# A change to a kernel

A Trainium2 kernel in raw Bass. Each change is traced through the code before it is run; then its result is given, and at the end why.

## The inputs

From the reference program:

~~~python
kernel_name = 'mk_adj_ffn_d2_adj_r2_f9a2c1'
~~~

The reference program's inputs, by name, type and shape:

~~~text
x: float32 [1354, 256]
adj: float32 [1354, 1354]
L0_gnn_weight: float32 [256, 256]
L0_gnn_bias: float32 [256]
L0_ffn_gate_w: float32 [8, 256]
L0_ffn_w1: float32 [8, 256, 128]
L0_ffn_b1: float32 [8, 128]
L0_ffn_w2: float32 [8, 128, 256]
L0_ffn_b2: float32 [8, 256]
L0_ffn_sw1: float32 [256, 256]
L0_ffn_sb1: float32 [256]
L0_ffn_sw2: float32 [256, 256]
L0_ffn_sb2: float32 [256]
L1_gnn_W: float32 [256, 256]
L1_ffn_Wq: float32 [256, 256]
L1_ffn_bq: float32 [256]
L1_ffn_Wk: float32 [256, 256]
L1_ffn_bk: float32 [256]
L1_ffn_Wv: float32 [256, 256]
L1_ffn_bv: float32 [256]
L1_ffn_Wo: float32 [256, 256]
L1_ffn_bo: float32 [256]
L1_ffn_g1: float32 [256]
L1_ffn_beta1: float32 [256]
L1_ffn_g2: float32 [256]
L1_ffn_beta2: float32 [256]
L1_ffn_Wg: float32 [256, 8]
L1_ffn_bg: float32 [8]
L1_ffn_W1: float32 [8, 256, 1024]
L1_ffn_b1: float32 [8, 1024]
L1_ffn_W2: float32 [8, 1024, 256]
L1_ffn_b2: float32 [8, 256]
~~~

## The kernel

This version passes the check below. Parts that the changes do not touch are left out, as marked.

~~~python
import numpy as np
import concourse.bass as bass
from concourse import mybir
from contextlib import ExitStack
F32 = mybir.dt.float32
F32R = mybir.dt.float32r
BF16 = mybir.dt.bfloat16
I32 = mybir.dt.int32
U32 = mybir.dt.uint32
ALU = mybir.AluOpType
ACT = mybir.ActivationFunctionType
AX = mybir.AxisListType
P = 128
R = 1354
D = 256
H2 = D // P
T = (R + P - 1) // P
LAST = R - (T - 1) * P
NC = 3
CW = 452
RW = NC * CW
G = (T + 1) // 2
E0, F0, S0 = 8, 128, 256
HEADS, DH = 8, 32
PAIRS = HEADS // 2
KA = 3 * DH
E1, HID = 8, 1024
FC = HID // P
SLOTS = (R + E1 * (P - 1)) // P
BLOB = 2 * H2 * HID + FC + D
NORM_EPS = 1e-8
LN_EPS = 1e-5
def rows(t):
    return P if t < T - 1 else LAST
def cols(t):
    return slice(t * P, t * P + rows(t))
def chunk(c):
    return slice(c * CW, (c + 1) * CW)
def build(nc, x, adjT, w_gnn, b_gnn, gate_wT, w1, b1T, w2, b2, sw1, sb1T, sw2, sb2, w_gnn1T,
          wq, bqT, wk, bkT, wv, bv, wo, bo, g1, beta1, g2, beta2, wg, bg, blob, out):
    ctx = ExitStack()
    with ctx:
        def sb(name, shape, dt=F32):
            return ctx.enter_context(nc.sbuf_tensor(name, shape, dt))
        def sem(name):
            return ctx.enter_context(nc.semaphore(name))
        ps = ctx.enter_context(nc.psum_tensor("ps", [P, 8, 512], F32))
        ident = sb("ident", [P, P])
        ones2 = sb("ones2", [P, 2])
        xt = sb("xt", [P, T, D])
        xn = sb("xn", [P, T, D])
        xT = sb("xT", [P, H2, RW])
        st = sb("st", [P, T, 6])
        mv = sb("mv", [P, T, 2])
        rstd = sb("rstd", [P, T])
        std = sb("std", [P, T])
        eps_s = sb("eps_s", [P, 1])
        w_gnn_s = sb("w_gnn_s", [P, H2, D])
        b_gnn_s = sb("b_gnn_s", [P, D])
        ht = sb("ht", [P, T, D])
        zero = sb("zero", [P, D])
        lg = sb("lg", [P, T, E0])
        top = sb("top", [P, T, 8])
        topi = sb("topi", [P, T, 8], U32)
        iota8 = sb("iota8", [P, E0])
        phase = ctx.enter_context(ExitStack())
        def sbp(name, shape, dt=F32):
            return phase.enter_context(nc.sbuf_tensor(name, shape, dt))
        adj = sbp("adj", [P, T, RW])
        hn = sbp("hn", [P, T, D])
        hT = sbp("hT", [P, H2, RW])
        sq = sbp("sq", [P, D])
        ss = sbp("ss", [P, T])
        norm = sbp("norm", [P, T])
        rnorm = sbp("rnorm", [P, T])
        NE = 2
        ex = sbp("ex", [P, NE, RW])
        ee = sbp("ee", [P, NE, RW])
        esum = sbp("esum", [P, RW])
        rden = sbp("rden", [P, T])
        EX = E0 + S0 // F0
        gate_s = sbp("gate_s", [P, H2, E0])
        w1_s = sbp("w1_s", [P, EX, H2, F0])
        w2_s = sbp("w2_s", [P, EX, D])
        b1_s = sbp("b1_s", [P, EX])
        b2_s = sbp("b2_s", [E0 + 1, D])
        mx = sbp("mx", [P, T])
        z = sbp("z", [P, T])
        topf = sbp("topf", [P, T, 2])
        pick = sbp("pick", [P, T, E0])
        comb = sbp("comb", [P, T, EX])
        combT = sbp("combT", [E0 + 1, RW])
        w_gnn1_s = sbp("w_gnn1_s", [P, H2, D])
        dg = sbp("dg", [P, T])
        dgs = sbp("dgs", [P, T])
        dscale = sbp("dscale", [P, T])
        phase.close()
        wq_s, wk_s, wv_s, wo_s = (sbp(f"w{n}_s", [P, H2, D]) for n in "qkvo")
        bq_s, bk_s = (sbp(f"b{n}_s", [P, H2]) for n in "qk")
        bv_s, bo_s, g1_s, beta1_s = (sbp(f"{n}_s", [P, D]) for n in ("bv", "bo", "g1", "beta1"))
# ... lines 101 to 103 left out
        NA = 3
# ... lines 105 to 107 left out
        NPT = 2
# ... lines 109 to 120 left out
        before = sbp("before", [P, P], BF16)
# ... lines 122 to 138 left out
        NW = 4
        TL = 3
# ... lines 141 to 146 left out
        xs_d = nc.dram_tensor("xs_scratch", [SLOTS * P, D], F32).ap()
        ys_d = nc.dram_tensor("ys_scratch", [SLOTS * P, D], F32).ap()
# ... lines 149 to 151 left out
        s_pad = sem("pads_cleared")
# ... lines 153 to 156 left out
        turn_turned, turn_even, turn_odd = (sem(f"transposes_{s}") for s in ("turned", "even_copied", "odd_copied"))
        class LN:
            def __init__(self, n):
                self.n, self.tiles = n, n * T
            def wait_tile(self, eng, t):
                eng.wait_ge(ln_done, self.tiles + t + 1)
        class Turn:
            def __init__(self, n):
                self.n, self.groups, self.half = n, n * G, n * G // 2
            def wait_group(self, eng, g):
                eng.wait_ge(turn_even, self.half + g // 2 + 1)
                if g:
                    eng.wait_ge(turn_odd, self.half + (g + 1) // 2)
        ln0 = LN(0)
        tx = Turn(0)
        s_h = sem("h_projected")
        s_hc = sem("h_copied")
        s_ss = sem("h_squares_summed")
        s_nm = sem("h_norm_ready")
        s_rn = sem("h_norm_inverted")
        s_hn = sem("h_normalised")
        th = Turn(1)
        s_sim = sem("sim_ready")
        s_exp = sem("sim_exp_ready")
        s_e = sem("edge_weights_ready")
        s_agg = sem("aggregated")
        s_es = sem("edge_sums_added")
        s_den = sem("denominators_ready")
        s_rd = sem("denominators_inverted")
        s_x1 = sem("x1_ready")
        ln1 = LN(1)
        tx1 = Turn(2)
        s_w0 = sem("layer0_expert_weights_loaded")
        s_init = sem("stage_b_constants_ready")
        s_lg = sem("gate_logits_ready")
# ... lines 192 to 197 left out
        s_up = sem("expert_up_ready")
        s_hid = sem("expert_hidden_ready")
        s_dn = sem("expert_down_ready")
        s_x2 = sem("x2_parts_added")
        ln2 = LN(2)
        s_self = sem("self_loops_added")
        s_dg = sem("diagonal_ready")
# ... lines 205 to 207 left out
        s_ga = sem("graph_product_even_copied")
        s_gv = sem("graph_product_odd_copied")
        s_t1 = sem("temp_ready")
        s_ts = sem("temp_scaled")
        s_p2 = sem("second_product_ready")
        s_rl = sem("second_product_rectified")
        s_x3 = sem("x3_ready")
        s_aw = sem("attention_weights_loaded")
        s_c3 = sem("stage_d_constants_ready")
        ln3 = LN(3)
        tx3 = Turn(3)
        s_dup = sem("pad_columns_doubled")
        s_pr = sem("projection_ready")
        s_pb = sem("projection_biased")
# ... lines 222 to 245 left out
        s_ew = sem("moe_small_weights_loaded")
        s_c4 = sem("stage_e_constants_ready")
        s_zd = sem("slots_zeroed")
        tx4 = Turn(4)
        s_l1 = sem("moe_logits_ready")
        s_k = sem("dispatch_steps")
        s_k2 = sem("best_expert_steps")
# ... lines 253 to 273 left out
        def ln_std(act, s, eps=LN_EPS):
            act.wait_ge(ln_mean, s.tiles + T)
            act.activation(std[:], mv[:, :, 1], ACT.Sqrt, bias=eps_s[:]).then_inc(ln_dev, 1)
        def ln_steps(v, s, src, dst, before=None):
            for t in range(T + 1):
                if t < T:
                    if before:
                        before(t)
                    v.bn_stats(st[:, t, :], src[:, t, :]).then_inc(ln_stats, 1)
                if t:
                    v.wait_ge(ln_stats, s.tiles + t)
                    v.bn_aggr(mv[:, t - 1, :], st[:, t - 1, :]).then_inc(ln_mean, 1)
            v.wait_ge(ln_dev, s.n + 1)
            v.reciprocal(rstd[:], std[:]).then_inc(ln_inv, 1)
            v.wait_ge(ln_inv, s.n + 1)
            for t in range(T):
                v.tensor_scalar(dst[:, t, :], src[:, t, :], mv[:, t, 0:1], rstd[:, t:t + 1],
                                ALU.subtract, ALU.mult).then_inc(ln_done, 1)
        def turn_pe(pe, s, src, ready, banks, before=0, after=None):
            for g in range(G):
                pe.wait_ge(ready, before + min(2 * g + 2, T))
                if g >= len(banks):
                    s.wait_group(pe, g - len(banks))
                b = ps[:, banks[g % len(banks)], :].rearrange("p (k c) -> p k c", k=H2)
                for t in range(2 * g, min(2 * g + 2, T)):
                    for k in range(H2):
                        m = pe.transpose(b[:, k, (t - 2 * g) * P:(t - 2 * g) * P + rows(t)],
                                         src[0:rows(t), t, k * P:(k + 1) * P], ident[0:rows(t), 0:rows(t)])
                m.then_inc(turn_turned, 1)
                if after:
                    after(g)
        def turn_copy(eng, s, dst, banks, odd):
            for g in range(odd, G, 2):
                n = sum(rows(t) for t in range(2 * g, min(2 * g + 2, T)))
                eng.wait_ge(turn_turned, s.groups + g + 1)
                b = ps[:, banks[g % len(banks)], :].rearrange("p (k c) -> p k c", k=H2)
                o = dst[:, :, 2 * g * P:2 * g * P + n]
                if odd:
                    eng.tensor_copy(o, b[:, :, 0:n]).then_inc(turn_odd, 1)
                else:
                    eng.activation(o, b[:, :, 0:n], ACT.Copy).then_inc(turn_even, 1)
        def group(g):
            return range(2 * g, min(2 * g + 2, T))
        def gshape(ap, g):
            return ap.rearrange("p (t d) -> p t d", t=2)[0:rows(2 * g), 0:len(group(g)), :]
        def project(pe, src, wait_group, w, done, banks, freed, per=2):
            for g in range(G):
                wait_group(pe, g)
                if g >= len(banks):
                    pe.wait_ge(freed, per * (g - len(banks) + 1))
                for t in group(g):
                    for k in range(H2):
                        m = pe.matmul(half(banks[g % len(banks)], t)[0:rows(t), :], src[:, k, cols(t)], w[:, k, :],
                                      start=(k == 0), stop=(k == H2 - 1))
                m.then_inc(done, 1)
        def half(bank, t):
            return ps[:, bank, (t % 2) * D:(t % 2 + 1) * D]
        STEPS = PAIRS * NC * T
        HALVES = 2 * (NC * T - 4)
        def max_item(q):
            p, r = q // (2 * NC * T), q % (2 * NC * T)
            return [(2 * T * (p + 1) + k // 2, k % 2) for k in range(4 * T) if p + 1 < PAIRS and k * HALVES // (4 * T) == r]
# ... lines 336 to 378 left out
            v.wait_ge(s_comb, 1)
        @block.sync
        def _(sp):
            sp.wait_ge(s_pad, 4)
            sp.dma_start(xt[:, 0:T - 1, :], x[0:(T - 1) * P, :].rearrange("(t p) d -> p t d", p=P)).then_inc(s_x, 16)
            sp.dma_start(xt[0:LAST, T - 1, :], x[(T - 1) * P:R, :]).then_inc(s_x, 16)
            sp.dma_start(w_gnn_s[:], w_gnn.rearrange("(k p) o -> p k o", p=P)).then_inc(s_wgnn, 16)
# ... lines 386 to 460 left out
        def _(pool):
            pool.memset(xt[:, T - 1, :], 0.0).then_inc(s_pad, 1)
            pool.memset(xT[:, :, R:RW], 0.0).then_inc(s_pad, 1)
            pool.memset(hT[:, :, R:RW], 0.0).then_inc(s_pad, 1)
            pool.memset(adj[:, :, R:RW], 0.0).then_inc(s_pad, 1)
            pool.memset(ht[:, T - 1, :], 0.0).then_inc(s_pad, 1)
            pool.memset(ss[:, :], 0.0).then_inc(s_pad, 1)
            pool.memset(ones2[:], 1.0).then_inc(s_pad, 1)
            pool.memset(eps_s[:], LN_EPS).then_inc(s_pad, 1)
            pool.memset(lg[:, T - 1, :], 0.0).then_inc(s_init, 1)
            pool.memset(comb[:, :, E0:EX], 1.0).then_inc(s_init, 1)
            pool.memset(combT[:], 1.0).then_inc(s_init, 1)
            pool.memset(dg[:], 1.0).then_inc(s_init, 1)
            pool.iota(iota8[:], [[1, E0]], base=0, channel_multiplier=0, allow_small_or_imprecise_dtypes=True).then_inc(s_init, 1)
            pool.memset(zero[:], 0.0).then_inc(s_c4, 1)
# ... lines 476 to 480 left out
            for t in range(T):
                ln0.wait_tile(pool, t)
                pool.tensor_tensor(xt[0:rows(t), t, :], xt[0:rows(t), t, :], b_gnn_s[0:rows(t), :], ALU.add).then_inc(s_xb, 1)
            for j in range(T - 1):
                pool.wait_ge(s_e, NC * (j + 1))
                if j == 0:
                    pool.tensor_copy(esum[:], ee[:, 0, :]).then_inc(s_es, 1)
                else:
                    pool.wait_ge(s_es, j)
                    pool.tensor_tensor(esum[:], esum[:], ee[:, j % NE, :], ALU.add).then_inc(s_es, 1)
            pool.wait_ge(s_e, NC * T)
            for t in range(T):
                a = adj[0:rows(t), t, cols(t)]
                pool.tensor_tensor(a, a, ident[0:rows(t), 0:rows(t)], ALU.add).then_inc(s_self, 1)
            pool.wait_ge(s_p2, 1)
            pool.wait_ge(s_rl, T)
            pool.memset(ones32[:], 1.0).then_inc(s_c3, 1)
            pool.wait_ge(s_c3, 1)
            pool.memset(aug[1][KA:KA + 1, :, :, :].bitcast(F32), 1.0).then_inc(s_c3, 1)
# ... lines 500 to 540 left out
        HB = (4, 5, 6, 7)
        SIMB = (6, 7)
        @block.tensor
        def _(pe):
# ... lines 545 to 549 left out
            def sim(j):
                for c in range(NC):
                    n = NC * j + c
                    if n >= 2:
                        pe.wait_ge(s_exp, n - 1)
                    else:
                        pe.wait_ge(s_ss, T)
                    for k in range(H2):
                        m = pe.matmul(ps[0:rows(j), SIMB[n % 2], 0:CW], hT[:, k, cols(j)], hT[:, k, chunk(c)],
                                      start=(k == 0), stop=(k == H2 - 1))
                    m.then_inc(s_sim, 1)
            th.wait_group(pe, G - 1)
            pe.wait_ge(s_pad, 8)
            sim(0)
            for j in range(T):
                if j + 1 < T:
                    sim(j + 1)
                pe.wait_ge(s_e, NC * (j + 1))
                for i in range(T):
                    m = pe.matmul(half(i // 2, i)[0:rows(i), :], ee[0:rows(j), j % NE, cols(i)], ht[0:rows(j), j, :],
                                  start=(j == 0 and i % 2 == 0), stop=(j == T - 1), skip_group_check=True)
                m.then_inc(s_agg, 1)
            pe.wait_ge(s_es, T - 1)
            pe.wait_ge(s_exp, NC * T)
# ... lines 574 to 578 left out
            turn_pe(pe, tx1, xn, ln_done, (0, 1, 2, 3), ln1.tiles)
            tx1.wait_group(pe, G - 1)
            pe.wait_ge(s_w0, 16 * (EX + 8))
            for t in range(T):
                for k in range(H2):
                    m = pe.matmul(ps[0:rows(t), 4, E0 * t:E0 * (t + 1)], xT[:, k, cols(t)], gate_s[:, k, :],
                                  start=(k == 0), stop=(k == H2 - 1))
            m.then_inc(s_lg, 1)
            def up(e):
                for c in range(NC):
                    if e:
                        pe.wait_ge(s_hid, NC * (e - 1) + c + 1)
                    for k in range(H2):
                        m = pe.matmul(ps[:, c, 0:CW], w1_s[:, e, k, :], xT[:, k, chunk(c)], start=(k == 0), stop=(k == H2 - 1))
                    m.then_inc(s_up, 1)
            def down(e):
                pe.wait_ge(s_hid, NC * (e + 1))
                for g in range(G):
                    n = G * e + g
                    if n >= 4:
                        pe.wait_ge(s_x2, T * ((n - 4) // G) + min(2 * ((n - 4) % G) + 2, T))
                    else:
                        pe.wait_ge(s_r, 1)
                    for t in group(g):
                        m = pe.matmul(half(4 + n % 4, t)[0:rows(t), :], ee[:, e % 2, cols(t)], w2_s[:, e, :],
                                      start=True, stop=(e < EX - 1))
                        if e == EX - 1:
                            m = pe.matmul(half(4 + n % 4, t)[0:rows(t), :], combT[:, cols(t)], b2_s[:], start=False, stop=True)
                    m.then_inc(s_dn, 1)
            up(0)
            for e in range(EX - 1):
                up(e + 1)
                down(e)
            pe.wait_ge(s_comb, 1)
            pe.wait_ge(s_hid, NC * EX)
            for t in range(T):
                m = pe.transpose(ps[0:E0, t // 4, t % 4 * P:t % 4 * P + rows(t)], comb[0:rows(t), t, 0:E0], ident[0:rows(t), 0:rows(t)])
            m.then_inc(s_ct, 1)
            pe.wait_ge(s_cc, NC)
            down(EX - 1)
            pe.wait_ge(s_self, T)
            for j in range(T):
                ln2.wait_tile(pe, j)
                for k in range(H2):
                    for c in range(NC):
                        m = pe.matmul(ps[:, NC * k + c, 0:CW], xn[0:rows(j), j, k * P:(k + 1) * P], adj[0:rows(j), j, chunk(c)],
                                      start=(j == 0), stop=(j == T - 1))
            m.then_inc(s_g, 1)
            def both_copied(eng, g):
                eng.wait_ge(s_ga, 1)
                eng.wait_ge(s_gv, 1)
            project(pe, hT, both_copied, w_gnn1_s, s_t1, (6, 7), s_ts)
            for j in range(T):
                pe.wait_ge(s_ts, j + 1)
                for i in range(T):
                    m = pe.matmul(half(i // 2, i)[0:rows(i), :], adj[0:rows(j), j, cols(i)], ht[0:rows(j), j, :],
                                  start=(j == 0 and i % 2 == 0), stop=(j == T - 1), skip_group_check=True)
            m.then_inc(s_p2, 1)
            turn_pe(pe, tx3, xn, ln_done, (6, 7), ln3.tiles)
            pe.wait_ge(s_aw, 16 * 10)
# ... lines 639 to 650 left out
            def rows2(i):
                return slice(i * P, min((i + 1) * P, RW))
# ... lines 653 to 709 left out
            def heads_ready(eng, g):
                eng.wait_ge(s_cx, NC * PAIRS)
# ... lines 712 to 769 left out
                slot_down(n)
        @block.scalar
        def _(act):
            act.wait_ge(s_pad, 8)
            ln_std(act, ln0)
            turn_copy(act, tx, xT, (0, 1, 2, 3), 0)
            for g in range(G):
# ... lines 777 to 783 left out
                                   accum_out=ss[0:rows(t), t:t + 1]).then_inc(s_ss, 1)
            act.wait_ge(s_ss, T)
            act.activation(norm[:], ss[:], ACT.Sqrt).then_inc(s_nm, 1)
            turn_copy(act, th, hT, (0, 1, 2, 3), 0)
            for j in range(T):
                for c in range(NC):
                    n = NC * j + c
                    act.wait_ge(s_sim, n + 1)
                    if j >= NE:
                        act.wait_ge(s_e, NC * (j - NE) + c + 1)
                    act.activation(ex[0:rows(j), j % NE, chunk(c)], ps[0:rows(j), SIMB[n % 2], 0:CW], ACT.Exp)\
                        .then_inc(s_exp, 1)
            ln_std(act, ln1)
            turn_copy(act, tx1, xT, (0, 1, 2, 3), 0)
            act.wait_ge(s_r, 3)
            act.activation(lg[:], lg[:], ACT.Exp).then_inc(s_er, 1)
            for e in range(EX):
                for c in range(NC):
                    act.wait_ge(s_up, NC * e + c + 1)
                    if e >= 2:
                        act.wait_ge(s_dn, G * (e - 1))
                    act.activation(ee[:, e % 2, chunk(c)], ps[:, c, 0:CW], ACT.Relu, bias=b1_s[:, e:e + 1]).then_inc(s_hid, 1)
            act.wait_ge(s_init, 5)
            act.wait_ge(s_ct, 1)
            for c in range(NC):
                n = min(512, R - 512 * c)
                act.activation(combT[0:E0, 512 * c:512 * c + n], ps[0:E0, c, 0:n], ACT.Copy).then_inc(s_cc, 1)
            act.wait_ge(s_dg, T)
            act.activation(dgs[:], dg[:], ACT.Sqrt).then_inc(s_dgs, 1)
            ln_std(act, ln2)
            act.wait_ge(s_g, 1)
            act.activation(hT[:, 0, :].rearrange("p (c w) -> p c w", c=NC), ps[:, 0:NC, 0:CW], ACT.Copy).then_inc(s_ga, 1)
            act.wait_ge(s_ds, 1)
            for t in range(T):
                act.wait_ge(s_t1, t // 2 + 1)
                act.activation(ht[0:rows(t), t, :], half(6 + t // 2 % 2, t)[0:rows(t), :], ACT.Copy,
                               scale=dscale[0:rows(t), t:t + 1]).then_inc(s_ts, 1)
            act.wait_ge(s_p2, 1)
            for t in range(T):
                act.activation(hn[0:rows(t), t, :], half(t // 2, t)[0:rows(t), :], ACT.Relu,
                               scale=dscale[0:rows(t), t:t + 1]).then_inc(s_rl, 1)
            ln_std(act, ln3)
            turn_copy(act, tx3, xT, (6, 7), 0)
# ... lines 827 to 862 left out
        def _(v):
# ... lines 864 to 870 left out
            v.wait_ge(s_rn, 2)
            for t in range(T):
                v.tensor_scalar(hn[:, t, :], ht[:, t, :], rnorm[:, t:t + 1], None, ALU.mult).then_inc(s_hn, 1)
            turn_copy(v, th, hT, (0, 1, 2, 3), 1)
            for j in range(T):
                if j < 3:
                    v.wait_ge(s_adj[j >= 2], 16 * (T - 2) if j >= 2 else 32)
# ... lines 878 to 881 left out
                    v.wait_ge(s_exp, NC * j + c + 1)
                    v.scalar_tensor_tensor(out=ee[0:rows(j), j % NE, chunk(c)], in0=adj[0:rows(j), j, chunk(c)], scalar=NORM_EPS,
                                           in1=ex[0:rows(j), j % NE, chunk(c)], op0=ALU.add, op1=ALU.mult).then_inc(s_e, 1)
            v.wait_ge(s_den, 1)
            d = ps[:, SIMB[0], 0:2 * T].rearrange("p (t a) -> p t a", a=2)
            v.reciprocal(rden[:, 0:T - 1], d[:, 0:T - 1, 0]).then_inc(s_rd, 1)
            v.reciprocal(rden[0:LAST, T - 1:T], d[0:LAST, T - 1, 0:1]).then_inc(s_rd, 1)
# ... lines 889 to 892 left out
                v.scalar_tensor_tensor(out=xt[0:rows(t), t, :], in0=half(t // 2, t)[0:rows(t), :], scalar=rden[0:rows(t), t:t + 1],
                                       in1=xt[0:rows(t), t, :], op0=ALU.mult, op1=ALU.add).then_inc(s_x1, 1)
            ln_steps(v, ln1, xt, xn, before=lambda t: v.wait_ge(s_x1, t + 1))
            turn_copy(v, tx1, xT, (0, 1, 2, 3), 1)
            route(v)
            for e in range(EX):
                for g in range(G):
                    v.wait_ge(s_dn, G * e + g + 1)
                    for t in group(g):
                        if e:
                            v.wait_ge(s_x2, T * (e - 1) + t + 1)
                        v.scalar_tensor_tensor(out=xt[0:rows(t), t, :], in0=half(4 + (G * e + g) % 4, t)[0:rows(t), :],
                                               scalar=comb[0:rows(t), t, e:e + 1], in1=xt[0:rows(t), t, :],
                                               op0=ALU.mult, op1=ALU.add).then_inc(s_x2, 1)
            v.wait_ge(s_self, T)
            for t in range(T):
                v.tensor_tensor_reduce(hn[0:rows(t), t, 0:rows(t)], adj[0:rows(t), t, cols(t)], ident[0:rows(t), 0:rows(t)],
                                       1.0, 0.0, ALU.mult, ALU.add, dg[0:rows(t), t:t + 1]).then_inc(s_dg, 1)
            ln_steps(v, ln2, xt, xn, before=lambda t: v.wait_ge(s_x2, T * (EX - 1) + t + 1))
            v.wait_ge(s_dgs, 1)
            v.reciprocal(dscale[:], dgs[:]).then_inc(s_ds, 1)
            v.wait_ge(s_g, 1)
            v.tensor_copy(hT[:, 1, :].rearrange("p (c w) -> p c w", c=NC), ps[:, NC:2 * NC, 0:CW]).then_inc(s_gv, 1)
            for t in range(T):
                v.wait_ge(s_rl, t + 1)
                v.tensor_tensor(xt[0:rows(t), t, :], xt[0:rows(t), t, :], hn[0:rows(t), t, :], ALU.add).then_inc(s_x3, 1)
            ln_steps(v, ln3, xt, xn, before=lambda t: v.wait_ge(s_x3, t + 1))
            turn_copy(v, tx3, xT, (6, 7), 1)
            v.wait_ge(turn_odd, tx3.half + G // 2)
# ... lines 922 to 950 left out
            NR = 4
# ... lines 952 to 1079 left out
def kernel(**inputs):
# ... lines 1081 to 1084 left out
    for name, a in layout({k: np.asarray(v) for k, v in inputs.items()}).items():
        arrays[f"in_{name}"] = a
        args.append(nc.dram_tensor(f"in_{name}", a.shape, mybir.dt.from_np(a.dtype), kind="ExternalInput").ap())
    args.append(nc.dram_tensor("out_x", (R, D), F32, kind="ExternalOutput").ap())
# ... lines 1089 to 1092 left out
~~~

## The check

Each version is built for the chip and then run in the instruction-level simulator with its race detector on. The run must end, and the outputs must be finite and agree with the reference within bounds. A version can fail by a data race, a semaphore race, a deadlock, NaN or inf, wrong values, a read of memory that it has not written, or a refusal by the build. The simulator fills memory that was never written with NaN and refuses most reads of bytes that still belong to an earlier tile.

## Change 1, to the kernel above

~~~diff
--- before.py
+++ after.py
@@ -44,20 +44,22 @@
             return ctx.enter_context(nc.sbuf_tensor(name, shape, dt))
         def sem(name):
             return ctx.enter_context(nc.semaphore(name))
+        def shared(home, name, shape):
+            with nc.sbuf_tensor(name, shape, F32) as plain:
+                pass
+            return plain, home.enter_context(nc.sbuf_tensor(f"{name}_r", shape, F32R))
         ps = ctx.enter_context(nc.psum_tensor("ps", [P, 8, 512], F32))
         ident = sb("ident", [P, P])
         ones2 = sb("ones2", [P, 2])
         xt = sb("xt", [P, T, D])
-        xn = sb("xn", [P, T, D])
+        xn, xn_r = shared(ctx, "xn", [P, T, D])
         xT = sb("xT", [P, H2, RW])
         st = sb("st", [P, T, 6])
         mv = sb("mv", [P, T, 2])
         rstd = sb("rstd", [P, T])
         std = sb("std", [P, T])
         eps_s = sb("eps_s", [P, 1])
-        w_gnn_s = sb("w_gnn_s", [P, H2, D])
-        b_gnn_s = sb("b_gnn_s", [P, D])
-        ht = sb("ht", [P, T, D])
+        ht, ht_r = shared(ctx, "ht", [P, T, D])
         zero = sb("zero", [P, D])
         lg = sb("lg", [P, T, E0])
         top = sb("top", [P, T, 8])
@@ -66,34 +68,48 @@
         phase = ctx.enter_context(ExitStack())
         def sbp(name, shape, dt=F32):
             return phase.enter_context(nc.sbuf_tensor(name, shape, dt))
-        adj = sbp("adj", [P, T, RW])
-        hn = sbp("hn", [P, T, D])
-        hT = sbp("hT", [P, H2, RW])
-        sq = sbp("sq", [P, D])
-        ss = sbp("ss", [P, T])
-        norm = sbp("norm", [P, T])
-        rnorm = sbp("rnorm", [P, T])
-        NE = 2
-        ex = sbp("ex", [P, NE, RW])
-        ee = sbp("ee", [P, NE, RW])
-        esum = sbp("esum", [P, RW])
-        rden = sbp("rden", [P, T])
-        EX = E0 + S0 // F0
-        gate_s = sbp("gate_s", [P, H2, E0])
-        w1_s = sbp("w1_s", [P, EX, H2, F0])
-        w2_s = sbp("w2_s", [P, EX, D])
-        b1_s = sbp("b1_s", [P, EX])
-        b2_s = sbp("b2_s", [E0 + 1, D])
-        mx = sbp("mx", [P, T])
-        z = sbp("z", [P, T])
-        topf = sbp("topf", [P, T, 2])
-        pick = sbp("pick", [P, T, E0])
-        comb = sbp("comb", [P, T, EX])
-        combT = sbp("combT", [E0 + 1, RW])
+        adj, adj_r = shared(phase, "adj", [P, T, RW])
         w_gnn1_s = sbp("w_gnn1_s", [P, H2, D])
         dg = sbp("dg", [P, T])
         dgs = sbp("dgs", [P, T])
         dscale = sbp("dscale", [P, T])
+        phase_ab = ctx.enter_context(ExitStack())
+        def sbab(name, shape, dt=F32):
+            return phase_ab.enter_context(nc.sbuf_tensor(name, shape, dt))
+        fT_hi = sbab("fT_hi", [P, H2, RW], F32R)
+        fT_lo = sbab("fT_lo", [P, H2, RW], F32R)
+        hn, hn_r = shared(phase_ab, "hn", [P, T, D])
+        EX = E0 + S0 // F0
+        w1_s, w1_lo = shared(phase_ab, "w1_s", [P, EX, H2, F0])
+        w2_s, w2_lo = shared(phase_ab, "w2_s", [P, EX, D])
+        ss = sbab("ss", [P, T])
+        norm = sbab("norm", [P, T])
+        rnorm = sbab("rnorm", [P, T])
+        NE = 2
+        ex, ex_r = shared(phase_ab, "ex", [P, NE, RW])
+        ee = sbab("ee", [P, NE, RW])
+        ee_hi = sbab("ee_hi", [P, NE, RW], F32R)
+        esum = sbab("esum", [P, RW])
+        rden = sbab("rden", [P, T])
+        w_gnn_s = sbab("w_gnn_s", [P, H2, D])
+        b_gnn_s = sbab("b_gnn_s", [P, D])
+        sq = sbab("sq", [P, D])
+        w1_hi = hn_r[:].rearrange("p t d -> p (t d)")[:, 0:EX * D].rearrange("p (e k f) -> p e k f", e=EX, k=H2)
+        w2_hi = ht_r[:, 0:EX, :]
+        gate_s, gate_lo = shared(phase_ab, "gate_s", [P, H2, E0])
+        gate_hi = sbab("gate_hi", [P, H2, E0], F32R)
+        b1_s = sbab("b1_s", [P, EX])
+        b2_s = sbab("b2_s", [E0 + 1, D])
+        mx = sbab("mx", [P, T])
+        z = sbab("z", [P, T])
+        topf = sbab("topf", [P, T, 2])
+        pick = sbab("pick", [P, T, E0])
+        comb = sbab("comb", [P, T, EX])
+        combT = esum
+        phase_ab.close()
+        adj_hi = sbp("adj_hi", [P, T, RW], F32R)
+        gT = sbp("gT", [P, H2, RW])
+        gy = sbp("gy", [P, T, D])
         phase.close()
         wq_s, wk_s, wv_s, wo_s = (sbp(f"w{n}_s", [P, H2, D]) for n in "qkvo")
         bq_s, bk_s = (sbp(f"b{n}_s", [P, H2]) for n in "qk")
@@ -161,31 +177,49 @@
             def wait_tile(self, eng, t):
                 eng.wait_ge(ln_done, self.tiles + t + 1)
         class Turn:
-            def __init__(self, n):
-                self.n, self.groups, self.half = n, n * G, n * G // 2
+            def __init__(self, n, plain):
+                self.groups, self.half = n * G, plain * G // 2
             def wait_group(self, eng, g):
                 eng.wait_ge(turn_even, self.half + g // 2 + 1)
                 if g:
                     eng.wait_ge(turn_odd, self.half + (g + 1) // 2)
+        class Split:
+            def __init__(self, n, m):
+                self.groups, self.m = n * G, m
+            def wait_group(self, eng, g):
+                eng.wait_ge(split_lo, self.m * G + g + 1)
+        split_hi, split_lo = (sem(f"transposes_{s}") for s in ("upper_part_copied", "low_part_ready"))
         ln0 = LN(0)
-        tx = Turn(0)
+        tx = Turn(0, 0)
         s_h = sem("h_projected")
         s_hc = sem("h_copied")
         s_ss = sem("h_squares_summed")
         s_nm = sem("h_norm_ready")
         s_rn = sem("h_norm_inverted")
         s_hn = sem("h_normalised")
-        th = Turn(1)
+        th = Split(1, 0)
         s_sim = sem("sim_ready")
         s_exp = sem("sim_exp_ready")
         s_e = sem("edge_weights_ready")
+        s_eh = sem("edge_weights_upper_ready")
+        s_el = sem("edge_weights_low_ready")
+        s_hh = sem("h_upper_ready")
+        s_hl = sem("h_low_ready")
+        s_ws = sem("layer0_weights_split")
+        s_hr = sem("hidden_upper_ready")
+        s_hd = sem("hidden_low_ready")
+        s_ah = sem("adj_upper_ready")
+        s_al = sem("adj_low_ready")
+        s_xh = sem("x2_upper_ready")
+        s_xl = sem("x2_low_ready")
+        s_tl = sem("temp_split")
         s_agg = sem("aggregated")
         s_es = sem("edge_sums_added")
         s_den = sem("denominators_ready")
         s_rd = sem("denominators_inverted")
         s_x1 = sem("x1_ready")
         ln1 = LN(1)
-        tx1 = Turn(2)
+        tx1 = Split(2, 1)
         s_w0 = sem("layer0_expert_weights_loaded")
         s_init = sem("stage_b_constants_ready")
         s_lg = sem("gate_logits_ready")
@@ -215,7 +249,7 @@
         s_aw = sem("attention_weights_loaded")
         s_c3 = sem("stage_d_constants_ready")
         ln3 = LN(3)
-        tx3 = Turn(3)
+        tx3 = Turn(3, 1)
         s_dup = sem("pad_columns_doubled")
         s_pr = sem("projection_ready")
         s_pb = sem("projection_biased")
@@ -246,7 +280,7 @@
         s_ew = sem("moe_small_weights_loaded")
         s_c4 = sem("stage_e_constants_ready")
         s_zd = sem("slots_zeroed")
-        tx4 = Turn(4)
+        tx4 = Turn(4, 2)
         s_l1 = sem("moe_logits_ready")
         s_k = sem("dispatch_steps")
         s_k2 = sem("best_expert_steps")
@@ -274,7 +308,7 @@
         def ln_std(act, s, eps=LN_EPS):
             act.wait_ge(ln_mean, s.tiles + T)
             act.activation(std[:], mv[:, :, 1], ACT.Sqrt, bias=eps_s[:]).then_inc(ln_dev, 1)
-        def ln_steps(v, s, src, dst, before=None):
+        def ln_steps(v, s, src, dst, before=None, after=None):
             for t in range(T + 1):
                 if t < T:
                     if before:
@@ -289,6 +323,8 @@
             for t in range(T):
                 v.tensor_scalar(dst[:, t, :], src[:, t, :], mv[:, t, 0:1], rstd[:, t:t + 1],
                                 ALU.subtract, ALU.mult).then_inc(ln_done, 1)
+                if after:
+                    after(t)
         def turn_pe(pe, s, src, ready, banks, before=0, after=None):
             for g in range(G):
                 pe.wait_ge(ready, before + min(2 * g + 2, T))
@@ -312,6 +348,21 @@
                     eng.tensor_copy(o, b[:, :, 0:n]).then_inc(turn_odd, 1)
                 else:
                     eng.activation(o, b[:, :, 0:n], ACT.Copy).then_inc(turn_even, 1)
+        def split_copy(eng, s, dst_hi, dst_lo, banks):
+            for g in range(G):
+                n = sum(rows(t) for t in range(2 * g, min(2 * g + 2, T)))
+                b = ps[:, banks[g % len(banks)], :].rearrange("p (k c) -> p k c", k=H2)[:, :, 0:n]
+                own = slice(2 * g * P, 2 * g * P + n)
+                if dst_lo is None:
+                    eng.wait_ge(turn_turned, s.groups + g + 1)
+                    eng.activation(dst_hi[:, :, own], b, ACT.Copy).then_inc(split_hi, 1)
+                else:
+                    eng.wait_ge(split_hi, s.m * G + g + 1)
+                    eng.tensor_tensor(dst_lo[:, :, own], b, dst_hi[:, :, own].bitcast(F32), ALU.subtract).then_inc(split_lo, 1)
+        def product3(pe, out, a, b, start, stop, skip=False):
+            for n, (p, q) in enumerate(((0, 0), (0, 1), (1, 0))):
+                m = pe.matmul(out, a[p], b[q], start=start and n == 0, stop=stop and n == 2, skip_group_check=skip)
+            return m
         def group(g):
             return range(2 * g, min(2 * g + 2, T))
         def gshape(ap, g):
@@ -379,7 +430,7 @@
             v.wait_ge(s_comb, 1)
         @block.sync
         def _(sp):
-            sp.wait_ge(s_pad, 4)
+            sp.wait_ge(s_pad, 5)
             sp.dma_start(xt[:, 0:T - 1, :], x[0:(T - 1) * P, :].rearrange("(t p) d -> p t d", p=P)).then_inc(s_x, 16)
             sp.dma_start(xt[0:LAST, T - 1, :], x[(T - 1) * P:R, :]).then_inc(s_x, 16)
             sp.dma_start(w_gnn_s[:], w_gnn.rearrange("(k p) o -> p k o", p=P)).then_inc(s_wgnn, 16)
@@ -461,15 +512,15 @@
         def _(pool):
             pool.memset(xt[:, T - 1, :], 0.0).then_inc(s_pad, 1)
             pool.memset(xT[:, :, R:RW], 0.0).then_inc(s_pad, 1)
-            pool.memset(hT[:, :, R:RW], 0.0).then_inc(s_pad, 1)
+            pool.memset(fT_hi[:, :, R:RW].bitcast(F32), 0.0).then_inc(s_pad, 1)
             pool.memset(adj[:, :, R:RW], 0.0).then_inc(s_pad, 1)
+            pool.memset(fT_lo[:, :, R:RW].bitcast(F32), 0.0).then_inc(s_pad, 1)
             pool.memset(ht[:, T - 1, :], 0.0).then_inc(s_pad, 1)
             pool.memset(ss[:, :], 0.0).then_inc(s_pad, 1)
             pool.memset(ones2[:], 1.0).then_inc(s_pad, 1)
             pool.memset(eps_s[:], LN_EPS).then_inc(s_pad, 1)
             pool.memset(lg[:, T - 1, :], 0.0).then_inc(s_init, 1)
             pool.memset(comb[:, :, E0:EX], 1.0).then_inc(s_init, 1)
-            pool.memset(combT[:], 1.0).then_inc(s_init, 1)
             pool.memset(dg[:], 1.0).then_inc(s_init, 1)
             pool.iota(iota8[:], [[1, E0]], base=0, channel_multiplier=0, allow_small_or_imprecise_dtypes=True).then_inc(s_init, 1)
             pool.memset(zero[:], 0.0).then_inc(s_c4, 1)
@@ -481,6 +532,9 @@
             for t in range(T):
                 ln0.wait_tile(pool, t)
                 pool.tensor_tensor(xt[0:rows(t), t, :], xt[0:rows(t), t, :], b_gnn_s[0:rows(t), :], ALU.add).then_inc(s_xb, 1)
+            pool.wait_ge(s_ss, T)
+            pool.wait_ge(turn_turned, th.groups + G)
+            pool.tensor_copy(hn_r[:], ht[:]).then_inc(s_hh, 1)
             for j in range(T - 1):
                 pool.wait_ge(s_e, NC * (j + 1))
                 if j == 0:
@@ -488,12 +542,29 @@
                 else:
                     pool.wait_ge(s_es, j)
                     pool.tensor_tensor(esum[:], esum[:], ee[:, j % NE, :], ALU.add).then_inc(s_es, 1)
+            pool.wait_ge(s_w0, 16 * (EX + 8))
+            pool.tensor_copy(gate_hi[:], gate_s[:]).then_inc(s_ws, 1)
+            pool.wait_ge(s_ws, 1)
+            pool.tensor_tensor(gate_lo[:], gate_s[:], gate_hi[:].bitcast(F32), ALU.subtract).then_inc(s_ws, 1)
+            pool.wait_ge(s_agg, T)
+            pool.tensor_copy(w1_hi, w1_s[:]).then_inc(s_ws, 1)
+            pool.wait_ge(s_ws, 3)
+            pool.tensor_tensor(w1_lo[:], w1_s[:], w1_hi.bitcast(F32), ALU.subtract).then_inc(s_ws, 1)
+            pool.tensor_copy(w2_hi, w2_s[:]).then_inc(s_ws, 1)
+            pool.wait_ge(s_ws, 5)
+            pool.tensor_tensor(w2_lo[:], w2_s[:], w2_hi.bitcast(F32), ALU.subtract).then_inc(s_ws, 1)
+            pool.wait_ge(s_den, 1)
+            pool.memset(combT[0:E0 + 1, :], 1.0).then_inc(s_init, 1)
             pool.wait_ge(s_e, NC * T)
             for t in range(T):
                 a = adj[0:rows(t), t, cols(t)]
                 pool.tensor_tensor(a, a, ident[0:rows(t), 0:rows(t)], ALU.add).then_inc(s_self, 1)
+            pool.wait_ge(s_dg, T)
+            for j in range(T):
+                pool.wait_ge(s_ah, j + 1)
+                pool.tensor_tensor(adj_r[0:rows(j), j, :], adj[0:rows(j), j, :], adj_hi[0:rows(j), j, :].bitcast(F32), ALU.subtract).then_inc(s_al, 1)
             pool.wait_ge(s_p2, 1)
-            pool.wait_ge(s_rl, T)
+            pool.wait_ge(s_x3, T)
             pool.memset(ones32[:], 1.0).then_inc(s_c3, 1)
             pool.wait_ge(s_c3, 1)
             pool.memset(aug[1][KA:KA + 1, :, :, :].bitcast(F32), 1.0).then_inc(s_c3, 1)
@@ -555,19 +626,21 @@
                     else:
                         pe.wait_ge(s_ss, T)
                     for k in range(H2):
-                        m = pe.matmul(ps[0:rows(j), SIMB[n % 2], 0:CW], hT[:, k, cols(j)], hT[:, k, chunk(c)],
-                                      start=(k == 0), stop=(k == H2 - 1))
+                        m = product3(pe, ps[0:rows(j), SIMB[n % 2], 0:CW], [f[:, k, cols(j)] for f in (fT_hi, fT_lo)],
+                                     [f[:, k, chunk(c)] for f in (fT_hi, fT_lo)], k == 0, k == H2 - 1)
                     m.then_inc(s_sim, 1)
             th.wait_group(pe, G - 1)
-            pe.wait_ge(s_pad, 8)
+            pe.wait_ge(s_pad, 9)
             sim(0)
             for j in range(T):
                 if j + 1 < T:
                     sim(j + 1)
-                pe.wait_ge(s_e, NC * (j + 1))
+                pe.wait_ge(s_el, j + 1)
+                if j == 0:
+                    pe.wait_ge(s_hl, 1)
                 for i in range(T):
-                    m = pe.matmul(half(i // 2, i)[0:rows(i), :], ee[0:rows(j), j % NE, cols(i)], ht[0:rows(j), j, :],
-                                  start=(j == 0 and i % 2 == 0), stop=(j == T - 1), skip_group_check=True)
+                    m = product3(pe, half(i // 2, i)[0:rows(i), :], [e[0:rows(j), j % NE, cols(i)] for e in (ee_hi, ex_r)],
+                                 [h[0:rows(j), j, :] for h in (hn_r, ht_r)], j == 0 and i % 2 == 0, j == T - 1, True)
                 m.then_inc(s_agg, 1)
             pe.wait_ge(s_es, T - 1)
             pe.wait_ge(s_exp, NC * T)
@@ -579,20 +652,26 @@
             turn_pe(pe, tx1, xn, ln_done, (0, 1, 2, 3), ln1.tiles)
             tx1.wait_group(pe, G - 1)
             pe.wait_ge(s_w0, 16 * (EX + 8))
+            pe.wait_ge(s_ws, 2)
             for t in range(T):
                 for k in range(H2):
-                    m = pe.matmul(ps[0:rows(t), 4, E0 * t:E0 * (t + 1)], xT[:, k, cols(t)], gate_s[:, k, :],
-                                  start=(k == 0), stop=(k == H2 - 1))
+                    m = product3(pe, ps[0:rows(t), 4, E0 * t:E0 * (t + 1)], [f[:, k, cols(t)] for f in (fT_hi, fT_lo)],
+                                 [g[:, k, :] for g in (gate_hi, gate_lo)], k == 0, k == H2 - 1)
             m.then_inc(s_lg, 1)
             def up(e):
                 for c in range(NC):
                     if e:
-                        pe.wait_ge(s_hid, NC * (e - 1) + c + 1)
+                        pe.wait_ge(s_hr, NC * (e - 1) + c + 1)
+                    else:
+                        pe.wait_ge(s_ws, 4)
                     for k in range(H2):
-                        m = pe.matmul(ps[:, c, 0:CW], w1_s[:, e, k, :], xT[:, k, chunk(c)], start=(k == 0), stop=(k == H2 - 1))
+                        m = product3(pe, ps[:, c, 0:CW], [w[:, e, k, :] for w in (w1_hi, w1_lo)],
+                                     [f[:, k, chunk(c)] for f in (fT_hi, fT_lo)], k == 0, k == H2 - 1)
                     m.then_inc(s_up, 1)
             def down(e):
-                pe.wait_ge(s_hid, NC * (e + 1))
+                pe.wait_ge(s_hd, e + 1)
+                if e == 0:
+                    pe.wait_ge(s_ws, 6)
                 for g in range(G):
                     n = G * e + g
                     if n >= 4:
@@ -600,39 +679,39 @@
                     else:
                         pe.wait_ge(s_r, 1)
                     for t in group(g):
-                        m = pe.matmul(half(4 + n % 4, t)[0:rows(t), :], ee[:, e % 2, cols(t)], w2_s[:, e, :],
-                                      start=True, stop=(e < EX - 1))
+                        m = product3(pe, half(4 + n % 4, t)[0:rows(t), :], [h[:, e % 2, cols(t)] for h in (ee_hi, ex_r)],
+                                     [w[:, e, :] for w in (w2_hi, w2_lo)], True, e < EX - 1)
                         if e == EX - 1:
-                            m = pe.matmul(half(4 + n % 4, t)[0:rows(t), :], combT[:, cols(t)], b2_s[:], start=False, stop=True)
+                            m = pe.matmul(half(4 + n % 4, t)[0:rows(t), :], combT[0:E0 + 1, cols(t)], b2_s[:], start=False, stop=True)
                     m.then_inc(s_dn, 1)
             up(0)
             for e in range(EX - 1):
                 up(e + 1)
                 down(e)
             pe.wait_ge(s_comb, 1)
-            pe.wait_ge(s_hid, NC * EX)
+            pe.wait_ge(s_hr, NC * EX)
             for t in range(T):
                 m = pe.transpose(ps[0:E0, t // 4, t % 4 * P:t % 4 * P + rows(t)], comb[0:rows(t), t, 0:E0], ident[0:rows(t), 0:rows(t)])
             m.then_inc(s_ct, 1)
             pe.wait_ge(s_cc, NC)
             down(EX - 1)
-            pe.wait_ge(s_self, T)
             for j in range(T):
-                ln2.wait_tile(pe, j)
+                pe.wait_ge(s_xl, j + 1)
+                pe.wait_ge(s_al, j + 1)
                 for k in range(H2):
                     for c in range(NC):
-                        m = pe.matmul(ps[:, NC * k + c, 0:CW], xn[0:rows(j), j, k * P:(k + 1) * P], adj[0:rows(j), j, chunk(c)],
-                                      start=(j == 0), stop=(j == T - 1))
+                        m = product3(pe, ps[:, NC * k + c, 0:CW], [x[0:rows(j), j, k * P:(k + 1) * P] for x in (ht_r, xn_r)],
+                                     [a[0:rows(j), j, chunk(c)] for a in (adj_hi, adj_r)], j == 0, j == T - 1)
             m.then_inc(s_g, 1)
             def both_copied(eng, g):
                 eng.wait_ge(s_ga, 1)
                 eng.wait_ge(s_gv, 1)
-            project(pe, hT, both_copied, w_gnn1_s, s_t1, (6, 7), s_ts)
+            project(pe, gT, both_copied, w_gnn1_s, s_t1, (6, 7), s_ts)
             for j in range(T):
-                pe.wait_ge(s_ts, j + 1)
+                pe.wait_ge(s_tl, 2 * (j + 1))
                 for i in range(T):
-                    m = pe.matmul(half(i // 2, i)[0:rows(i), :], adj[0:rows(j), j, cols(i)], ht[0:rows(j), j, :],
-                                  start=(j == 0 and i % 2 == 0), stop=(j == T - 1), skip_group_check=True)
+                    m = product3(pe, half(i // 2, i)[0:rows(i), :], [a[0:rows(j), j, cols(i)] for a in (adj_hi, adj_r)],
+                                 [x[0:rows(j), j, :] for x in (xn_r, ht_r)], j == 0 and i % 2 == 0, j == T - 1, True)
             m.then_inc(s_p2, 1)
             turn_pe(pe, tx3, xn, ln_done, (6, 7), ln3.tiles)
             pe.wait_ge(s_aw, 16 * 10)
@@ -770,7 +849,7 @@
                 slot_down(n)
         @block.scalar
         def _(act):
-            act.wait_ge(s_pad, 8)
+            act.wait_ge(s_pad, 9)
             ln_std(act, ln0)
             turn_copy(act, tx, xT, (0, 1, 2, 3), 0)
             for g in range(G):
@@ -784,35 +863,50 @@
                                    accum_out=ss[0:rows(t), t:t + 1]).then_inc(s_ss, 1)
             act.wait_ge(s_ss, T)
             act.activation(norm[:], ss[:], ACT.Sqrt).then_inc(s_nm, 1)
-            turn_copy(act, th, hT, (0, 1, 2, 3), 0)
+            split_copy(act, th, fT_hi, None, (0, 1, 2, 3))
             for j in range(T):
                 for c in range(NC):
                     n = NC * j + c
                     act.wait_ge(s_sim, n + 1)
-                    if j >= NE:
-                        act.wait_ge(s_e, NC * (j - NE) + c + 1)
+                    if j >= NE and c == 0:
+                        act.wait_ge(s_agg, j - NE + 1)
                     act.activation(ex[0:rows(j), j % NE, chunk(c)], ps[0:rows(j), SIMB[n % 2], 0:CW], ACT.Exp)\
                         .then_inc(s_exp, 1)
+                act.wait_ge(s_e, NC * (j + 1))
+                act.activation(ee_hi[0:rows(j), j % NE, :], ee[0:rows(j), j % NE, :], ACT.Copy).then_inc(s_eh, 1)
             ln_std(act, ln1)
-            turn_copy(act, tx1, xT, (0, 1, 2, 3), 0)
+            split_copy(act, tx1, fT_hi, None, (0, 1, 2, 3))
             act.wait_ge(s_r, 3)
             act.activation(lg[:], lg[:], ACT.Exp).then_inc(s_er, 1)
             for e in range(EX):
                 for c in range(NC):
                     act.wait_ge(s_up, NC * e + c + 1)
-                    if e >= 2:
+                    if e >= 2 and c == 0:
                         act.wait_ge(s_dn, G * (e - 1))
                     act.activation(ee[:, e % 2, chunk(c)], ps[:, c, 0:CW], ACT.Relu, bias=b1_s[:, e:e + 1]).then_inc(s_hid, 1)
+                    act.activation(ee_hi[:, e % 2, chunk(c)], ps[:, c, 0:CW], ACT.Relu, bias=b1_s[:, e:e + 1]).then_inc(s_hr, 1)
             act.wait_ge(s_init, 5)
             act.wait_ge(s_ct, 1)
             for c in range(NC):
                 n = min(512, R - 512 * c)
                 act.activation(combT[0:E0, 512 * c:512 * c + n], ps[0:E0, c, 0:n], ACT.Copy).then_inc(s_cc, 1)
+            def upper_graph(j):
+                act.activation(adj_hi[0:rows(j), j, :], adj[0:rows(j), j, :], ACT.Copy).then_inc(s_ah, 1)
+            AH = 5
             act.wait_ge(s_dg, T)
+            act.wait_ge(s_up, NC * EX)
+            for j in range(AH):
+                upper_graph(j)
             act.activation(dgs[:], dg[:], ACT.Sqrt).then_inc(s_dgs, 1)
             ln_std(act, ln2)
+            act.wait_ge(s_dn, G * EX)
+            for t in range(T):
+                ln2.wait_tile(act, t)
+                act.activation(ht_r[:, t, :], xn[:, t, :], ACT.Copy).then_inc(s_xh, 1)
+                if AH + t < T:
+                    upper_graph(AH + t)
             act.wait_ge(s_g, 1)
-            act.activation(hT[:, 0, :].rearrange("p (c w) -> p c w", c=NC), ps[:, 0:NC, 0:CW], ACT.Copy).then_inc(s_ga, 1)
+            act.activation(gT[:, 0, :].rearrange("p (c w) -> p c w", c=NC), ps[:, 0:NC, 0:CW], ACT.Copy).then_inc(s_ga, 1)
             act.wait_ge(s_ds, 1)
             for t in range(T):
                 act.wait_ge(s_t1, t // 2 + 1)
@@ -820,7 +914,7 @@
                                scale=dscale[0:rows(t), t:t + 1]).then_inc(s_ts, 1)
             act.wait_ge(s_p2, 1)
             for t in range(T):
-                act.activation(hn[0:rows(t), t, :], half(t // 2, t)[0:rows(t), :], ACT.Relu,
+                act.activation(gy[0:rows(t), t, :], half(t // 2, t)[0:rows(t), :], ACT.Relu,
                                scale=dscale[0:rows(t), t:t + 1]).then_inc(s_rl, 1)
             ln_std(act, ln3)
             turn_copy(act, tx3, xT, (6, 7), 0)
@@ -871,7 +965,9 @@
             v.wait_ge(s_rn, 2)
             for t in range(T):
                 v.tensor_scalar(hn[:, t, :], ht[:, t, :], rnorm[:, t:t + 1], None, ALU.mult).then_inc(s_hn, 1)
-            turn_copy(v, th, hT, (0, 1, 2, 3), 1)
+            split_copy(v, th, fT_hi, fT_lo, (0, 1, 2, 3))
+            v.wait_ge(s_hh, 1)
+            v.tensor_tensor(ht_r[:], ht[:], hn_r[:].bitcast(F32), ALU.subtract).then_inc(s_hl, 1)
             for j in range(T):
                 if j < 3:
                     v.wait_ge(s_adj[j >= 2], 16 * (T - 2) if j >= 2 else 32)
@@ -882,6 +978,9 @@
                     v.wait_ge(s_exp, NC * j + c + 1)
                     v.scalar_tensor_tensor(out=ee[0:rows(j), j % NE, chunk(c)], in0=adj[0:rows(j), j, chunk(c)], scalar=NORM_EPS,
                                            in1=ex[0:rows(j), j % NE, chunk(c)], op0=ALU.add, op1=ALU.mult).then_inc(s_e, 1)
+                v.wait_ge(s_eh, j + 1)
+                v.tensor_tensor(ex_r[0:rows(j), j % NE, :], ee[0:rows(j), j % NE, :], ee_hi[0:rows(j), j % NE, :].bitcast(F32),
+                                ALU.subtract).then_inc(s_el, 1)
             v.wait_ge(s_den, 1)
             d = ps[:, SIMB[0], 0:2 * T].rearrange("p (t a) -> p t a", a=2)
             v.reciprocal(rden[:, 0:T - 1], d[:, 0:T - 1, 0]).then_inc(s_rd, 1)
@@ -893,9 +992,20 @@
                 v.scalar_tensor_tensor(out=xt[0:rows(t), t, :], in0=half(t // 2, t)[0:rows(t), :], scalar=rden[0:rows(t), t:t + 1],
                                        in1=xt[0:rows(t), t, :], op0=ALU.mult, op1=ALU.add).then_inc(s_x1, 1)
             ln_steps(v, ln1, xt, xn, before=lambda t: v.wait_ge(s_x1, t + 1))
-            turn_copy(v, tx1, xT, (0, 1, 2, 3), 1)
+            split_copy(v, tx1, fT_hi, fT_lo, (0, 1, 2, 3))
             route(v)
+            def hidden_low(e):
+                v.wait_ge(s_hr, NC * (e + 1))
+                v.tensor_tensor(ex_r[:, e % 2, :], ee[:, e % 2, :], ee_hi[:, e % 2, :].bitcast(F32), ALU.subtract).then_inc(s_hd, 1)
+            hidden_low(0)
             for e in range(EX):
+                if e == EX // 2:
+                    v.wait_ge(s_self, T)
+                    for t in range(T):
+                        if t:
+                            v.wait_ge(s_dg, t)
+                        v.tensor_tensor_reduce(sq[0:rows(t), 0:rows(t)], adj[0:rows(t), t, cols(t)], ident[0:rows(t), 0:rows(t)],
+                                               1.0, 0.0, ALU.mult, ALU.add, dg[0:rows(t), t:t + 1]).then_inc(s_dg, 1)
                 for g in range(G):
                     v.wait_ge(s_dn, G * e + g + 1)
                     for t in group(g):
@@ -904,18 +1014,26 @@
                         v.scalar_tensor_tensor(out=xt[0:rows(t), t, :], in0=half(4 + (G * e + g) % 4, t)[0:rows(t), :],
                                                scalar=comb[0:rows(t), t, e:e + 1], in1=xt[0:rows(t), t, :],
                                                op0=ALU.mult, op1=ALU.add).then_inc(s_x2, 1)
-            v.wait_ge(s_self, T)
-            for t in range(T):
-                v.tensor_tensor_reduce(hn[0:rows(t), t, 0:rows(t)], adj[0:rows(t), t, cols(t)], ident[0:rows(t), 0:rows(t)],
-                                       1.0, 0.0, ALU.mult, ALU.add, dg[0:rows(t), t:t + 1]).then_inc(s_dg, 1)
-            ln_steps(v, ln2, xt, xn, before=lambda t: v.wait_ge(s_x2, T * (EX - 1) + t + 1))
+                if e + 1 < EX:
+                    hidden_low(e + 1)
+            def x2_low(t):
+                if t:
+                    v.wait_ge(s_xh, t)
+                    v.tensor_tensor(xn_r[:, t - 1, :], xn[:, t - 1, :], ht_r[:, t - 1, :].bitcast(F32), ALU.subtract).then_inc(s_xl, 1)
+            ln_steps(v, ln2, xt, xn, before=lambda t: v.wait_ge(s_x2, T * (EX - 1) + t + 1), after=x2_low)
+            x2_low(T)
             v.wait_ge(s_dgs, 1)
             v.reciprocal(dscale[:], dgs[:]).then_inc(s_ds, 1)
             v.wait_ge(s_g, 1)
-            v.tensor_copy(hT[:, 1, :].rearrange("p (c w) -> p c w", c=NC), ps[:, NC:2 * NC, 0:CW]).then_inc(s_gv, 1)
+            v.tensor_copy(gT[:, 1, :].rearrange("p (c w) -> p c w", c=NC), ps[:, NC:2 * NC, 0:CW]).then_inc(s_gv, 1)
+            for t in range(T):
+                v.wait_ge(s_ts, t + 1)
+                v.tensor_copy(xn_r[0:rows(t), t, :], ht[0:rows(t), t, :]).then_inc(s_tl, 1)
+                v.wait_ge(s_tl, 2 * t + 1)
+                v.tensor_tensor(ht_r[0:rows(t), t, :], ht[0:rows(t), t, :], xn_r[0:rows(t), t, :].bitcast(F32), ALU.subtract).then_inc(s_tl, 1)
             for t in range(T):
                 v.wait_ge(s_rl, t + 1)
-                v.tensor_tensor(xt[0:rows(t), t, :], xt[0:rows(t), t, :], hn[0:rows(t), t, :], ALU.add).then_inc(s_x3, 1)
+                v.tensor_tensor(xt[0:rows(t), t, :], xt[0:rows(t), t, :], gy[0:rows(t), t, :], ALU.add).then_inc(s_x3, 1)
             ln_steps(v, ln3, xt, xn, before=lambda t: v.wait_ge(s_x3, t + 1))
             turn_copy(v, tx3, xT, (6, 7), 1)
             v.wait_ge(turn_odd, tx3.half + G // 2)
~~~

### Trace

1. Hunks in order.
- `shared` opens and frees an F32 tensor, then allocates an F32R one; used for xn, ht, adj, hn, w1_s, w2_s, ex, gate_s.
- Allocation: new scope `phase_ab`; new fT_hi, fT_lo, ee_hi, gate_hi; `w1_hi` views hn_r, `w2_hi` views ht_r, `combT = esum`; adj_hi, gT, gy are allocated after `phase_ab.close()`.
- `Turn(n, plain)`, new `Split`, new semaphores; `ln_steps` gains `after`; `split_copy`, `product3`.
- SP: `s_pad` 4→5. Pool: pad memsets, hi/lo splits, combT memset moved, `s_rl`→`s_x3`.
- PE: matmuls become `product3`; waits move to s_el, s_hl, s_ws, s_hr, s_hd, s_xl, s_al, s_tl.
- ACT and DVE: upper copies, low subtractions, `upper_graph`, diagonal reduce moved to e = 5.

2. Constants: T = 11, LAST = 74, RW = 1356, G = 6, EX = 10, NC = 3, NE = 2.

3. Space per partition. Persistent: ident 512, xt/xn/ht 3×11264, xT 10848, zero 1024, small tensors about 1540: 47716. `phase`: adj 59664, w_gnn1_s 2048, 132: 61844; running 109560. `phase_ab`: fT 2×10848, hn 11264, w1 10240, w2 10240, ex/ee/ee_hi 3×10848, esum 5424, w_gnn_s 2048, 2×1024, gates 128, b2_s 1024, small about 1270: 97926. Total 207486 B against about 212992 B, 5.4 KiB spare before padding. After the close: 109560 + 59664 + 10848 + 11264 = 191336. Both fit, provided each freed plain tensor is overlaid by its `_r` twin, which the code relies on.

4. Overlay of the late tensors, as offsets from the start of `phase_ab`: fT_hi 0–10848, fT_lo –21696, hn (w1_hi) –32960, w1 –43200, w2 –53440, ss/norm/rnorm –53572, ex –64420, ee –75268, ee_hi –86116. adj_hi spans 0–59664 with tile j at 5424·j; gT 59664–70512; gy 70512–81776.
- j = 0..4 end at 27120, inside fT and w1_hi. Last readers are `up(9)`; `act.wait_ge(s_up, NC * EX)` = 30 stands before them.
- j = 5..10 cover w1, w2_lo and ex_r, read by `down(9)`; `act.wait_ge(s_dn, G * EX)` precedes them, and hidden_low(9) is behind `s_hd` 10 before `down(9)`.
- gT and gy are written after `s_g` and `s_p2`, past every `down`. sq and esum lie above gy. This overlay is ordered.

5. Counts. Pool now has nine `s_pad` memsets; ACT and PE wait 9; SP's 5 covers xt and adj pads. `s_init`: lg, comb, dg, iota, then the moved combT memset = 5, so `act.wait_ge(s_init, 5)` orders the memset before the combT copies; `s_den` 1 orders it after the denominator reads of esum. `route` is left out; a wait on `s_init` 5 there is met without a cycle, since Pool needs only s_w0, s_agg 11, s_den. `turn_turned` groups 0, 6, 12, 18, 24; even/odd halves 0, 3, 6 for the three plain turns; `split_lo` reaches 6 after th and 12 after tx1. All agree.

6. Edge stage, ex and ee_hi slots. At j = 2 ACT waits `s_agg` 1 before overwriting ex slot 0, whose ex_r was read by aggregation 0. PE issues sim(2) after aggregation 0 and before aggregation 1; sim(2) chunk 2 (n = 8) needs `s_exp` 7, the exp of n = 6, which needs `s_agg` 1, already issued. Chunk 0 of sim(1) needs `s_exp` 2; ACT's ee_hi copy for j = 0 needs `s_e` 3, from DVE after `s_exp` 3; sim(1) chunk 2 needs `s_exp` 4, which follows that copy. No cycle. ex_r is written after `s_eh`, which follows `s_e` for all three chunks. The DVE waits that guard ee against Pool's esum are in lines left out.

7. hn_r and ht_r. Pool's copy waits `s_ss` 11 and `turn_turned` 12, so the transposes of hn are done; those needed `s_hn`, so DVE's reads of ht are done too. DVE rewrites ht after `s_hh`; PE waits `s_hl`. `ht[:]` tile 10 rows 74+ were zeroed. w1_hi and w2_hi are written after `s_agg` 11, the last read of hn_r and ht_r.

8. `s_ws`. Increments 4 (w1_lo) and 5 (w2_hi copy) are issued on Pool with no wait between, and PE waits 4. The Trainium skill, GPSIMD Engine Reference, gives each Q7 core its own 16 partitions in strict order and completion when all eight finish, so w1_lo completes first. This one closes.

9. Expert stage: who orders the write of `ee` before its new reader? The writer is ACT: `act.activation(ee[:, e % 2, chunk(c)], ... ACT.Relu ...).then_inc(s_hid, 1)`, followed by the ee_hi activation with `s_hr`. The reader is DVE `hidden_low`: `v.wait_ge(s_hr, NC * (e + 1))`, then it reads `ee[:, e % 2, :]`. Both waits on `s_hid` were removed from PE, so `s_hid` has no waiter among the printed lines. For e = 0, `s_hr` 3 is raised by the ee_hi write of chunk 2; the ee write of chunk 2 is the instruction just before, on the same queue. The Trainium skill, PSUM — Partial Sum Buffer, calls the ScalarE queue strict FIFO, and the two instructions have equal shape, so the later increment follows the earlier write if completion keeps that order; the skill does not state write visibility for it. The same reliance frees bank c for `up(e)` through `s_hr` alone. Kept as a risk; increments counted in order on one engine, such as `s_hid` in the old waits, presume in-order completion as well.

10. Slot reuse in experts. At e = 2 ACT waits `s_dn` 6: `down(0)` done, which followed `s_hd` 1, so DVE's read of ee slot 0 is done. hidden_low(e+1) writes ex_r slot (e+1)%2, last read by `down(e-1)`, behind DVE's `s_dn` waits. At e = 0 ACT's writes follow `s_up`, after all aggregation. `up(2)` needs `s_hr` 4..6; `down(1)` needs `s_hd` 2, issued after DVE's adds for e = 0. No cycle.

11. Graph stage. The reduce at e = 5 waits `s_self` 11, chains on `s_dg` for sq. Pool's in-place adj_r waits `s_dg` 11 and `s_ah`. ACT writes ht_r (over w2_hi) after `s_dn` 60 and `ln_done`. `x2_low(t)` waits `s_xh` t; ACT needs `ln_done` tile t-1, issued earlier. adj pads R:RW are zero, so both parts are zero. ACT rewrites ht after `s_t1`, which follows `s_g`; DVE's xn_r write follows `s_g` and `s_ts`; `s_tl` 2(j+1) gates PE, ending at 22. ln3 overwrites xn after `s_x3`, behind `s_rl` and `s_p2`.

12. PSUM flags. `start and n == 0` keeps one clearing matmul per bank for paired halves; the odd half overwrites on cleared bits, then accumulates. Gate output columns 8t in bank 4 finish each group before the next start. Free sizes 452, 256 and 8 are even; stationary widths 128 and 74. The Trainium skill does not say whether float32r sizes must be even. Three terms drop only lo×lo, so the values stay near fp32.

13. Weighing. No deadlock, count mismatch or unwritten read was found, and space fits. The riskiest new access is DVE's read of `ee` in `hidden_low`, closed by `v.wait_ge(s_hr, NC * (e + 1))` through ACT's queue order; next come the aliased tensors and float32r rules at build. A pass is forecast, with a data race as the likeliest alternative.

Verdict before the run: it passes the check (chance of passing: 60 in 100).

### Result

The version passed the check.

## Why change 1 passed

A near version read memory that it had not written, or went out of bounds:

~~~text
RuntimeError: Attempt to read data for sbuf tensor hn (id: 32) accessed memory that's potentially conflicting with
  - hn_r (line 50, 
~~~

From that version to this one:

~~~diff
--- before.py
+++ after.py
@@ -968,5 +968,5 @@
             split_copy(v, th, fT_hi, fT_lo, (0, 1, 2, 3))
             v.wait_ge(s_hh, 1)
-            v.tensor_tensor(ht_r[:], ht[:], hn[:], ALU.subtract).then_inc(s_hl, 1)
+            v.tensor_tensor(ht_r[:], ht[:], hn_r[:].bitcast(F32), ALU.subtract).then_inc(s_hl, 1)
             for j in range(T):
                 if j < 3:
@@ -1020,5 +1020,5 @@
                 if t:
                     v.wait_ge(s_xh, t)
-                    v.tensor_tensor(xn_r[:, t - 1, :], xn[:, t - 1, :], ht[:, t - 1, :], ALU.subtract).then_inc(s_xl, 1)
+                    v.tensor_tensor(xn_r[:, t - 1, :], xn[:, t - 1, :], ht_r[:, t - 1, :].bitcast(F32), ALU.subtract).then_inc(s_xl, 1)
             ln_steps(v, ln2, xt, xn, before=lambda t: v.wait_ge(s_x2, T * (EX - 1) + t + 1), after=x2_low)
             x2_low(T)
@@ -1031,5 +1031,5 @@
                 v.tensor_copy(xn_r[0:rows(t), t, :], ht[0:rows(t), t, :]).then_inc(s_tl, 1)
                 v.wait_ge(s_tl, 2 * t + 1)
-                v.tensor_tensor(ht_r[0:rows(t), t, :], ht[0:rows(t), t, :], xn[0:rows(t), t, :], ALU.subtract).then_inc(s_tl, 1)
+                v.tensor_tensor(ht_r[0:rows(t), t, :], ht[0:rows(t), t, :], xn_r[0:rows(t), t, :].bitcast(F32), ALU.subtract).then_inc(s_tl, 1)
             for t in range(T):
                 v.wait_ge(s_rl, t + 1)
~~~

`shared` frees an F32 tensor and allocates an F32R twin, so `hn` and `hn_r` are two names over overlapping bytes; the message confirms the overlap. The rule comes from the check and the message, not from a skill page: the simulator refuses most reads of bytes under a name other than the one that last wrote them.

The tightest place is the split of `ht`. Pool writes `pool.tensor_copy(hn_r[:], ht[:]).then_inc(s_hh, 1)`, after which those bytes belong to `hn_r`. DVE waits on `s_hh` 1 and subtracts `hn_r[:].bitcast(F32)`, the writer's name viewed as F32. The near version had the same wait but read `hn[:]`, and the simulator refused a read of `hn` "potentially conflicting with" `hn_r`. The message quotes no instruction, but this is the only differing line that names `hn`.

The other two hunks follow the same pattern (not run, since the first refusal stopped the simulation). ACT writes `ht_r[:, t, :]`, so `x2_low` reads `ht_r[:, t - 1, :].bitcast(F32)`. DVE writes `xn_r[0:rows(t), t, :]`, so the next subtraction reads `xn_r`. The first operands `ht` and `xn` were last written under their plain names.

On a chip both names likely give the same bytes (not run). The wait on `s_hr` standing in for the write of `ee` passed the race detector, which settles nothing about the chip.

The trace in hindsight. Steps 4, 7 and 11 decided it by ordering the overlaid writes, but none tested which name each read uses, where the near version failed.

False: step 3, "small about 1270" and "207486"; the small tensors sum to 1184, `phase_ab` to 97840, the total to 207400. Step 4, w1 "read by `down(9)`"; `up` reads it, and `s_up` 30 covers it. Step 5, Pool "needs only s_w0, s_agg 11, s_den"; it also waits on `s_ss` 11, `turn_turned` 12 and `s_e` 30. Step 9, "Both waits on `s_hid`"; three were removed. Step 12, "one clearing matmul per bank for paired halves", does not hold for `down`, where each half starts with `True`; it is harmless, since the even half's group is finished by then.

The pass settles space, the float32r build and the detector's acceptance of steps 8 and 9. Steps 5, 6 and 7 leaned on left-out lines.

To carry over. When a change lays two named tensors over the same SBUF bytes (an F32 tensor and its F32R twin), check for every read which name last wrote those bytes, as well as the semaphore order. The simulator refuses most reads under the other name even when the wait is right.
